# A change to a kernel

A Trainium2 kernel in raw Bass. Each change is traced through the code before it is run; then its result is given, and at the end why.

## The inputs

From the reference program:

~~~python
kernel_name = 'mk_adj_ffn_d1_adj_r2_cd6fce'
_drawn_inputs = setup_inputs
def setup_inputs(seed: int=0):
    np.random.seed(seed)
    _w = jnp.asarray
    def _rec_inputs():
        import jax
        import jax.numpy as jnp
        _gk = jax.random.key(seed)
        x = -0.0005207 + 1.001 * jax.random.normal(jax.random.fold_in(_gk, 1), (1354, 128), jnp.float32)
        _a = jax.random.bernoulli(jax.random.fold_in(_gk, 2), 0.0118168, (1354, 1354))
        adj = _a.astype(jnp.int32)
        return (x, adj)
    x, adj = _rec_inputs()
    def _L0_gnn_setup():
        import jax, jax.numpy as jnp
        import numpy as np
        NEG_INF = -9000000000000000.0
        key = jax.random.key(seed)
        k1, k2, k3 = jax.random.split(key, 3)
        N, D = (4096, 128)
        h = jax.random.normal(k1, (N, D), dtype=jnp.float32)
        adj = jax.random.randint(k2, (N, N), 0, 2, dtype=jnp.int32)
        a = jax.random.normal(k3, (2 * D, 1), dtype=jnp.float32) * 0.1
        return {'h': h, 'adj': adj, 'a': a}
    _L0_gnn_all = _L0_gnn_setup()
    _L0_gnn_in = {k: v for k, v in _L0_gnn_all.items() if k in ('a',)}
    del _L0_gnn_all
    def _L0_ffn_setup():
        import jax, jax.numpy as jnp
        import numpy as np
        D_IN, D_HID, D_OUT = (128, 256, 128)
        N_EXPERTS, TOP_K = (64, 2)
        B, S = (8, 2048)
        key = jax.random.key(seed)
        ks = jax.random.split(key, 8)
        scale_in = 1.0 / np.sqrt(D_IN)
        scale_hid = 1.0 / np.sqrt(D_HID)
        return {'x': jax.random.normal(ks[0], (B, S, D_IN), dtype=jnp.float32), 'Wr': jax.random.uniform(ks[1], (D_IN, N_EXPERTS), jnp.float32, -scale_in, scale_in), 'br': jax.random.uniform(ks[2], (N_EXPERTS,), jnp.float32, -scale_in, scale_in), 'W1': jax.random.uniform(ks[3], (N_EXPERTS, D_IN, D_HID), jnp.float32, -scale_in, scale_in), 'b1': jax.random.uniform(ks[4], (N_EXPERTS, D_HID), jnp.float32, -scale_in, scale_in), 'W2': jax.random.uniform(ks[5], (N_EXPERTS, D_HID, D_OUT), jnp.float32, -scale_hid, scale_hid), 'b2': jax.random.uniform(ks[6], (N_EXPERTS, D_OUT), jnp.float32, -scale_hid, scale_hid)}
    _L0_ffn_all = _L0_ffn_setup()
    _L0_ffn_in = {k: v for k, v in _L0_ffn_all.items() if k in ('Wr', 'br', 'W1', 'b1', 'W2', 'b2')}
    del _L0_ffn_all
    return {'x': x, 'adj': adj, 'L0_gnn_a': _L0_gnn_in['a'], 'L0_ffn_Wr': _L0_ffn_in['Wr'], 'L0_ffn_br': _L0_ffn_in['br'], 'L0_ffn_W1': _L0_ffn_in['W1'], 'L0_ffn_b1': _L0_ffn_in['b1'], 'L0_ffn_W2': _L0_ffn_in['W2'], 'L0_ffn_b2': _L0_ffn_in['b2']}
def setup_inputs(seed=0):
    import zlib
    import numpy as np
    out = dict(_drawn_inputs(seed))
    spreads = {}
    factors = {'L0_ffn_b1': 4.105}
    for name, (base, spread) in spreads.items():
        noise = np.random.default_rng([zlib.crc32(name.encode()), seed]).standard_normal(out[name].shape)
        drawn = base * np.exp(spread * noise) if base else spread * noise
        out[name] = jnp.asarray(drawn.astype(out[name].dtype))
    for name, factor in factors.items():
        out[name] = (out[name] * factor).astype(out[name].dtype)
    return out
~~~

## The kernel

This version passes the check below. Parts that the changes do not touch are left out, as marked.

~~~python
from contextlib import ExitStack
import concourse.bass as bass
from concourse import mybir
F32 = mybir.dt.float32
BF16 = mybir.dt.bfloat16
I32 = mybir.dt.int32
U32 = mybir.dt.uint32
ALU = mybir.AluOpType
ACT = mybir.ActivationFunctionType
AX_X = mybir.AxisListType.X
P = 128
BANK = 512
FILL = 12
FAR = 2.0 ** 60
ALPHA = 0.2
EPS = 1e-5
PAIR = 144
CAP = 96
TOP = PAIR - CAP
RING = 16
OUTS = 4
AHEAD = 30
ADJ = 4
SLOTS, TOK, TOP0, ROW, ROW_ALL = 128, 130, 131, 133, 139
class Steps:
    def __init__(self, eng, sem):
        self.eng, self.sem, self.n = eng, sem, 0
    def tick(self, ins):
        self.n += 1
        ins.then_inc(self.sem, 1)
        return self.n
    def after(self, n):
        self.eng.wait_ge(self.sem, n)
    def link(self, ins):
        self.after(self.tick(ins))
def gat_moe(nc, x, adj, a, Wr, br, W1, b1, W2, b2, out):
    N, D = x.shape
    E, _, H = W1.shape
    HC = H // P
    NT = -(-N // P)
    LAST = N - P * (NT - 1)
    NP = NT * P
    NCH = -(-NP // BANK)
    TPC = BANK // P
    JP = E // 2
    MT = JP * PAIR // P
    WPAIRS = AHEAD // 2
    assert D == P and H == 2 * P and NT == 11 and NCH == 3 and JP % RING == 0 and RING * PAIR % P == 0
    ctx = ExitStack()
    with ctx:
        def sb(name, shape, dt=F32):
            return ctx.enter_context(nc.sbuf_tensor(name, shape, dt))
        def sem(name):
            return ctx.enter_context(nc.semaphore(name))
        banks = [ctx.enter_context(nc.psum_tensor(f"bank{i}", [P, BANK], F32)) for i in range(8)]
        pt_bank, rank_bank, o_bank, xh2T_bank, c_bank = banks[0:3], banks[3], banks[4:6], banks[6], banks[7]
        y_bank, h_bank, x_bank, back_bank = banks[0:2], (banks[2], banks[6]), banks[4:6], (banks[7], banks[3])
        padded = nc.dram_tensor("padded_rows", [MT * P + NP, ROW], F32, kind="Internal").ap()
        y_dram = nc.dram_tensor("expert_rows", [2 * NP + MT * P, D], F32, kind="Internal").ap()
# ... lines 60 to 63 left out
        Wr_sb = sb("Wr_sb", [P, E])
        br_row = sb("br_row", [1, E])
# ... lines 66 to 68 left out
        before = sb("before", [P, P], BF16)
        ones_bf = sb("ones_bf", [P, P], BF16)
        ones_f = sb("ones_f", [P, P])
        iota_e = sb("iota_e", [P, E])
        slot_row = sb("slot_row", [P, MT])
        spare_row = sb("spare_row", [P, MT])
        idle_bf = sb("idle_bf", [P, BANK], BF16)
        first_slot = sb("first_slot", [1, E])
        next_slot = sb("next_slot", [1, 2, E])
        neg_half = sb("neg_half", [P, NT])
        bn = sb("bn", [P, NT, 6])
        mv = sb("mv", [P, NT, 2])
# ... lines 81 to 99 left out
        rows2 = sb("rows2", [P, NT, ROW_ALL])
        xh2T = sb("xh2T", [P, 2, P])
        idx8 = sb("idx8", [P, 2, 8], U32)
        oh = sb("oh", [P, NT, 2, E], BF16)
# ... lines 104 to 110 left out
        counts = sb("counts", [1, E])
# ... lines 112 to 131 left out
        xg = adj_sb.rearrange("p a j -> p (a j)").bitcast(F32)[:, 0:MT * ROW].rearrange("p (m c) -> p m c", c=ROW)
# ... lines 133 to 135 left out
        y2 = pT
# ... lines 137 to 176 left out
        logit_ps = sem("logit_ps")
        top_ready = sem("top_ready")
        zeros_ready = sem("zeros_ready")
        const_made = sem("const_made")
        tok_made = sem("tok_made")
        oh_ready = sem("oh_ready")
# ... lines 183 to 185 left out
        g_exp_ready = sem("g_exp_ready")
        rank_ps = sem("rank_ps")
        rank_read = sem("rank_read")
        slots_ready = sem("slots_ready")
        scattered = sem("scattered")
        odd_from_ready = sem("odd_from_ready")
        general_ready = sem("general_ready")
        xg_in = [sem(f"xg_in{i}") for i in range(4)]
# ... lines 194 to 200 left out
        yT_ready = sem("yT_ready")
# ... lines 202 to 209 left out
        g_hid = sem("g_hid")
        g_y_ps = sem("g_y_ps")
        g_add = sem("g_add")
        SUMS = [(0, 5), (5, NT - 1), (NT - 1, NT)]
        y2_in = [sem(f"y2_in{i}") for i in range(len(SUMS))]
        sums_done = [sem(f"sums_done{i}") for i in range(len(SUMS))]
        out_written = sem("out_written")
        dve_link = sem("dve_link")
        pool_link = sem("pool_link")
        passed = sem("passed")
        ZEROS = 5
        LOADS = 4
        CONSTANTS = 11
        BATCHES = ((0, 2), (2, 4)) + tuple((v, v + 1) for v in range(4, NT))
        PLACE_AT = {v1 + 2: b for b, (v0, v1) in enumerate(BATCHES)}
        SCATTER_FIRST = {10: (6,)}
        SCATTER_AT = {5: (0, 1), 7: (2, 3), 8: (4,), 9: (5,), 10: (7,), 11: (8,), 12: (9,), 13: (10,)}
        ON_DVE = 8
        GROUPS = ((0, 3), (3, 9), (9, 18), (18, MT))
        META_AT = {1: 0, 5: 1, 11: 2, 19: 3}
        def rows_of(t):
            return P if t < NT - 1 else LAST
        def chunk_tiles(c):
            return list(range(c * TPC, min((c + 1) * TPC, NT)))
        def has(u):
            return 0 <= u < NT
        def attention_steps(step):
            for t in range(-2, NT + 3):
                step(t, t % 2)
        def needs(eng, semaphore, value):
            if value > 0:
                eng.wait_ge(semaphore, value)
        def wait_apart(eng, semaphore, value):
            eng.wait_ge(semaphore, value)
            eng.sem_inc(passed, 1)
        def tiles3(buf, k, n):
            return buf[:, 0:k * P].rearrange("p (t c) -> p t c", c=P)[:, :, 0:n]
        def take_general(eng):
            eng.wait_ge(general_ready, 1)
            return eng.value_load(general_i[0:1, 0:1], min_val=0, max_val=1)
        def tiles_for(j):
            return -(-PAIR * (j + 1) // P)
        def last_pair_of(m):
            return (P * m + P - 1) // PAIR
        def tokens_at(e):
            return 0 if e < 0 else tiles_for(min(e // 2 + 1, JP - 1))
        def back_at(e):
            return sum(2 * last_pair_of(m) + 4 <= e for m in range(MT))
        def ring_col(j):
            return j % RING * PAIR
        def batch_of(v):
            return next(b for b, (v0, v1) in enumerate(BATCHES) if v0 <= v < v1)
        def group_of(m):
            return next(g for g, (m0, m1) in enumerate(GROUPS) if m0 <= m < m1)
        RT = RING * PAIR // P
        signed_slots = rank_bank[:, 0:2 * E].rearrange("p (g e) -> p g e", e=E)
        batch_counts = rank_bank[0:1, 2 * E:3 * E]
        block = ctx.enter_context(nc.Block())
        @block.sync
        def _(sp):
            for c in range(NCH):
# ... lines 271 to 273 left out
                if c == NCH - 1:
                    sp.dma_start(x_sb[0:LAST, NT - 1, :], x[P * (NT - 1):N, :]).then_inc(x_in[c], 16)
            for t in range(ADJ):
                sp.dma_start(adj_sb[:, t, :], adj[t * P:(t + 1) * P, :]).then_inc(adj_in[t], 16)
            def load_weights(slot, e0):
                sp.dma_start(w1_ring[:, 2 * slot:2 * slot + 2, :],
                             W1[e0:e0 + 2, :, :].rearrange("e p h -> p e h")).then_inc(w_in[slot], 16)
                sp.dma_start(w2_ring[:, 2 * slot:2 * slot + 2, :, :].rearrange("p e c d -> p (e c) d"),
                             W2[e0:e0 + 2, :, :].rearrange("e (c p) d -> p (e c) d", p=P)).then_inc(w_in[slot], 16)
# ... lines 283 to 285 left out
            def step(t, par):
                u = t + ADJ + 1
                if ADJ <= u < NT:
                    sp.wait_ge(low_ready, u - ADJ + 1)
                    n = rows_of(u)
                    sp.dma_start(adj_sb[0:n, u % ADJ, :], adj[u * P:u * P + n, :]).then_inc(adj_in[u % ADJ], 16)
                if 0 <= t < WPAIRS:
                    if t == AHEAD // 2 - 4:
                        sp.wait_ge(blank_out, 16)
                    load_weights(t, 2 * t)
            attention_steps(step)
            for k in range(NT + 3, WPAIRS):
                load_weights(k, 2 * k)
            sp.wait_ge(scattered, 16 * 2 * NT)
            for g, (m0, m1) in enumerate(GROUPS):
                sp.dma_start(xg[:, m0:m1, :], padded[m0 * P:m1 * P, :].rearrange("(m p) c -> p m c", p=P)
                             ).then_inc(xg_in[g], 16)
            general = take_general(sp)
            with sp.If(general > 0):
                for k in range(WPAIRS):
                    sp.wait_ge(w_in[k], 32)
                for g in range(len(GROUPS)):
                    sp.wait_ge(xg_in[g], 16)
                with sp.Fori(0, E // 2) as i:
                    for u in range(2):
# ... lines 311 to 317 left out
            with sp.Else():
                for j in range(WPAIRS, JP):
                    sp.wait_ge(y_ps, 2 * (j - WPAIRS) + 2)
                    load_weights(j % WPAIRS, 2 * j)
                for i in range(OUTS):
                    sp.wait_ge(y_out[i], 16 * MT // OUTS)
                for g, (t0, t1) in enumerate(SUMS):
                    n = rows_of(t0)
                    sp.dma_start(y2[0:n, 0, t0:t1, :], y_dram[0:NP, :].rearrange("(t p) d -> p t d", p=P)[0:n, t0:t1, :]
                                 ).then_inc(y2_in[g], 16)
            for g, (t0, t1) in enumerate(SUMS):
                sp.wait_ge(sums_done[g], 1)
                n = rows_of(t0)
                sp.dma_start(out[t0 * P:t0 * P + (t1 - t0 - 1) * P + n, :].rearrange("(t p) d -> p t d", p=n),
                             x1[0:n, t0:t1, :]).then_inc(out_written, 16)
            sp.wait_ge(out_written, 16 * len(SUMS))
        @block.gpsimd
        def _(pool):
# ... lines 336 to 343 left out
            for c in range(NCH):
# ... lines 345 to 347 left out
                pool.tensor_tensor(rstd[:, ts], ve[:, ts], neg_half[:, ts], ALU.pow).then_inc(rstd_ready, 1)
            pool.memset(ones_bf[:, :], 1.0).then_inc(const_made, 1)
            pool.memset(oh[:, NT - 1, :, :], 0.0).then_inc(const_made, 1)
            pool.memset(rows2[:, NT - 1, TOP0:ROW], 0.0).then_inc(const_made, 1)
            pool.iota(iota_e[:, :], [[1, E]], base=0, channel_multiplier=0,
                      allow_small_or_imprecise_dtypes=True).then_inc(const_made, 1)
            for slots in (first_slot[:, :], next_slot[:, 0, :]):
                by_pair = slots.rearrange("o (j k) -> o j k", k=2)
                pool.iota(by_pair[:, :, 0], [[PAIR, JP]], base=0, channel_multiplier=0,
                          allow_small_or_imprecise_dtypes=True).then_inc(const_made, 1)
                pool.iota(by_pair[:, :, 1], [[-PAIR, JP]], base=1 - PAIR, channel_multiplier=0,
                          allow_small_or_imprecise_dtypes=True).then_inc(const_made, 1)
            pool.iota(slot_row[:, :], [[P, MT]], base=0, channel_multiplier=1,
                      allow_small_or_imprecise_dtypes=True).then_inc(const_made, 1)
            pool.iota(spare_row[:, :], [[P, MT]], base=2 * NP, channel_multiplier=1,
                      allow_small_or_imprecise_dtypes=True).then_inc(const_made, 1)
            pool.iota(rows2[:, :, TOK], [[P, NT]], base=NP, channel_multiplier=1,
                      allow_small_or_imprecise_dtypes=True).then_inc(tok_made, 1)
            pool.wait_ge(const_made, CONSTANTS - 1)
            pool.affine_select(out=before[:, :], in_=ones_bf[:, :], compare_op=ALU.is_gt, fill=0.0, base=0,
                               pattern=[[1, P]], channel_multiplier=-1).then_inc(const_made, 1)
            def scatter(u):
                n = rows_of(u)
                pool.wait_ge(slots_ready, batch_of(u) + 1)
                for k in range(2):
                    pool.indirect_dma_start(padded, bass.IndirectOffsetOnAxis(ap=slots2[0:n, u, k:k + 1], axis=0),
                                            rows2[0:n, u, 0:ROW], None).then_inc(scattered, 16)
            def step(t, par):
                q = (par + 1) % 2
                for v in SCATTER_FIRST.get(t, ()):
                    scatter(v)
                if has(t - 1):
                    n = rows_of(t - 1)
                    pool.wait_ge(ve2_ready, t)
                    pool.tensor_tensor(rstd2[0:n, q:q + 1], ve2[0:n, q:q + 1], neg_half[0:n, 0:1],
                                       ALU.pow).then_inc(rstd2_ready, 1)
                    if t - 1 < ON_DVE:
                        pool.wait_ge(rstd2_ready, t)
                        pool.tensor_scalar(rows2[0:n, t - 1, 0:D], x1[0:n, t - 1, :], mv2[0:n, q, 0:1], rstd2[0:n, q:q + 1],
                                           ALU.subtract, ALU.mult).then_inc(xh2_ready, 1)
                for v in SCATTER_AT.get(t, ()):
                    if v == 0:
                        pool.wait_ge(blank_out, 16)
                        pool.wait_ge(tok_made, 1)
                    if v >= ON_DVE:
                        pool.wait_ge(xh2_ready, v + 1)
                    scatter(v)
# ... lines 395 to 404 left out
        def _(act):
# ... lines 406 to 415 left out
            def w2_copied(c):
                js = slice(c * BANK, min((c + 1) * BANK, N))
                act.wait_ge(w2bc_ps, c + 1)
                act.activation(aw2_bc[:, js], banks[3 + c][:, 0:js.stop - js.start], ACT.Copy,
                               scale=1.0 / FAR).then_inc(w2bc_ready[c], 1)
            def first_relu(c):
                js = slice(c * BANK, min((c + 1) * BANK, N))
                act.wait_ge(w2bc_ready[c], 1)
                return act.activation(relu_s[:, 0, js], aw2_bc[:, js], ACT.Relu, bias=w1s[:, 0:1], scale=(1.0 - ALPHA) / ALPHA)
# ... lines 425 to 431 left out
            def step(t, par):
                n = rows_of(t)
                q = (par + 1) % 2
                if has(t + 2) and t != -2:
                    m = rows_of(t + 2)
                    needs(act, z_ready, t + 1)
                    act.wait_ge(w1_ready, t + 3)
                    act.activation(relu_s[0:m, par, 0:N], aw2_bc[0:m, 0:N], ACT.Relu, bias=w1s[0:m, t + 2:t + 3],
                                   scale=(1.0 - ALPHA) / ALPHA).then_inc(relu_ready, 1)
                if has(t):
                    needs(act, o_ps, t - 1)
                    for c in range(NCH):
                        k = len(chunk_tiles(c))
                        act.wait_ge(pT_ps, 3 * t + c + 1)
                        act.copy(pT[:, par, c * TPC:c * TPC + k, 0:n], tiles3(pt_bank[c], k, n)).then_inc(pT_act, 1)
                if has(t - 2):
                    m = rows_of(t - 2)
                    act.wait_ge(xh2T_ps, t - 1)
                    act.copy(xh2T[:, par, 0:m], xh2T_bank[:, 0:m]).then_inc(xh2T_ready, 1)
                if has(t + 1):
                    m = rows_of(t + 1)
                    act.wait_ge(z_ready, t + 2)
                    act.activation(soft[0:m, q, 0:N], soft[0:m, q, 0:N], ACT.Exp, bias=zmin[0:m, q:q + 1],
                                   scale=-1.0).then_inc(p_ready, 1)
                if t == 0:
                    act.wait_ge(bT_ps, 1)
                    act.copy(b1T[:, :, :], c_bank[:, 0:HC * E].rearrange("p (c e) -> p c e", c=HC)).then_inc(bT_ready, 1)
                    act.copy(b2T[:, :], c_bank[:, HC * E:HC * E + E]).then_inc(bT_ready, 1)
            attention_steps(step)
            def tokens(m):
                r = m % RT
                act.wait_ge(xT_ps, m + 1)
                if m >= RT:
                    act.wait_ge(h_ps, 2 * last_pair_of(m - RT) + 2)
                act.copy(xT[:, r * P:(r + 1) * P], x_bank[m % 2][:, 0:P]).then_inc(xT_ready, 1)
            def rows(m):
                if m == GROUPS[group_of(m)][0]:
                    act.wait_ge(meta_ready, group_of(m) + 1)
                act.wait_ge(back_ps, m + 1)
                if m >= OUTS:
                    act.wait_ge(y_out[m % OUTS], 16 * (m // OUTS))
                act.activation(y_rows[:, m % OUTS, :], back_bank[m % 2][:, 0:D], ACT.Copy,
                               scale=gate[:, m:m + 1]).then_inc(rows_ready, 1)
            def gate_exponent(g):
                ms = slice(*GROUPS[g])
                act.wait_ge(diff_ready, g + 1)
                act.activation(ge[:, ms], diff[:, ms], ACT.Exp).then_inc(gexp_ready, 1)
# ... lines 479 to 486 left out
            with act.Else():
# ... lines 488 to 494 left out
                for i in range(OUTS):
                    act.wait_ge(y_out[i], 16 * MT // OUTS)
                for g, (t0, t1) in enumerate(SUMS):
                    n = rows_of(t0)
                    act.dma_start(y2[0:n, 1, t0:t1, :], y_dram[NP:2 * NP, :].rearrange("(t p) d -> p t d", p=P)[0:n, t0:t1, :]
                                  ).then_inc(y2_in[g], 16)
        @block.tensor
        def _(pe):
            def keep_clock(bank, n):
                for _ in range(n):
                    pe.matmul(bank[:, :], idle_bf[:, 0:P], idle_bf[:, :], start=True, stop=True)
# ... lines 506 to 508 left out
            def h_transposed(c):
                pe.wait_ge(h_ready, c + 1)
                for t in chunk_tiles(c):
                    last = pe.transpose(banks[c][:, t % TPC * P:(t % TPC + 1) * P], hx[:, t, 0:D], identf[:, :])
                last.then_inc(hT_ps, 1)
            def w2_broadcast(c):
                w = min(BANK, NP - c * BANK)
                pe.wait_ge(hT_ready, c + 1)
                pe.matmul(banks[3 + c][:, 0:w], a2_bc[:, :], hT[:, c * BANK:c * BANK + w],
                          start=True, stop=True).then_inc(w2bc_ps, 1)
# ... lines 519 to 527 left out
            for c in range(HC):
                pe.transpose(c_bank[:, c * E:(c + 1) * E], b1_sb[:, c * P:(c + 1) * P], identf[0:E, 0:E])
            pe.transpose(c_bank[:, HC * E:HC * E + E], b2_sb[:, :], identf[0:E, 0:E]).then_inc(bT_ps, 1)
            pe.wait_ge(zeros_ready, ZEROS)
            keep_clock(xh2T_bank, 10)
            def ranks(b):
                v0, v1 = BATCHES[b]
                if b == 0:
                    pe.wait_ge(const_made, CONSTANTS)
                needs(pe, rank_read, 2 * b)
                for v in range(v0, v1):
                    pe.matmul(signed_slots[:, v - v0, :], ones_f[0:1, :], next_slot[:, b % 2, :], start=True, stop=False)
                    if v == v0:
                        pe.wait_ge(oh_ready, b + 1)
                    for u in range(v0, v):
                        pe.matmul(signed_slots[:, v - v0, :], ones_bf[:, :], oh[:, u, 0, :], start=False, stop=False)
                        pe.matmul(signed_slots[:, v - v0, :], ones_bf[:, :], oh[:, u, 1, :], start=False, stop=False)
                    pe.matmul(signed_slots[:, v - v0, :], before[:, :], oh[:, v, 0, :], start=False, stop=False)
                    pe.matmul(signed_slots[:, v - v0, :], before[:, :], oh[:, v, 1, :], start=False, stop=True)
                for v in range(v0, v1):
                    pe.matmul(batch_counts, ones_bf[:, 0:1], oh[:, v, 0, :], start=(v == v0), stop=False)
                    last = pe.matmul(batch_counts, ones_bf[:, 0:1], oh[:, v, 1, :], start=False, stop=(v == v1 - 1))
                last.then_inc(rank_ps, 1)
            def step(t, par):
                n = rows_of(t)
                def transpose_p(c):
                    needs(pe, pT_act, 3 * t - 2 + c)
                    if c == 0:
                        if t == NT - 1:
                            keep_clock(pt_bank[0], 10)
                        pe.wait_ge(p_ready, t + 1)
                    for j in chunk_tiles(c):
                        o = j % TPC * P
                        last = pe.transpose(pt_bank[c][:, o:o + n], soft[0:n, par, j * P:(j + 1) * P], identf[0:n, 0:n])
                    last.then_inc(pT_ps, 1)
                def weigh(c):
                    pe.wait_ge(pT_act, 3 * t + 1 + c)
                    if c == 0:
                        needs(pe, mv2_ready, t - 1)
                    for j in chunk_tiles(c):
                        last = pe.matmul(o_bank[par][0:n, 0:D + 1], pT[:, par, j, 0:n], hx[:, j, :],
                                         start=(j == 0), stop=(j == NT - 1))
                    if c == NCH - 1:
                        last.then_inc(o_ps, 1)
                if has(t):
                    transpose_p(0)
                    transpose_p(1)
                if has(t - 2):
                    m = rows_of(t - 2)
                    pe.wait_ge(xh2_ready, t - 1)
                    needs(pe, xh2T_ready, t - 2)
                    pe.transpose(xh2T_bank[:, 0:m], rows2[0:m, t - 2, 0:D], identf[0:m, 0:m]).then_inc(xh2T_ps, 1)
                if has(t):
                    transpose_p(2)
                if has(t):
                    weigh(0)
                    weigh(1)
                if t in PLACE_AT:
                    ranks(PLACE_AT[t])
                if has(t - 2):
                    if t == 2:
                        pe.wait_ge(bT_ready, 2)
                    needs(pe, top_ready, t - 2)
                    pe.matmul(c_bank[0:m, 0:E], ones_f[0:1, 0:m], br_row[:, :], start=True, stop=False)
                    pe.wait_ge(xh2T_ready, t - 1)
                    pe.matmul(c_bank[0:m, 0:E], xh2T[:, par, 0:m], Wr_sb[:, :], start=False, stop=True).then_inc(logit_ps, 1)
                if has(t):
                    weigh(2)
            attention_steps(step)
            def tokens(m):
                g = group_of(m)
                if m == GROUPS[g][0]:
                    pe.wait_ge(xg_in[g], 16)
                needs(pe, xT_ready, m - 1)
                pe.transpose(x_bank[m % 2][:, 0:P], xg[:, m, 0:D], identf[:, :]).then_inc(xT_ps, 1)
            def first_layer(e):
                j, k = divmod(e, 2)
# ... lines 605 to 614 left out
            def second_layer(e):
                j, k = divmod(e, 2)
                s = j % WPAIRS * 2 + k
                pe.wait_ge(hid_ready, 2 * (e + 1))
                needs(pe, yT_ready, e - 1)
                for c in range(HC):
                    last = pe.matmul(y_bank[k][:, 0:CAP], w2_ring[:, s, c, :], hidden[:, e % 4, c, 0:CAP],
                                     start=(c == 0), stop=(c == HC - 1))
                last.then_inc(y_ps, 1)
            def back(m):
                r = m % RT
                pe.wait_ge(yT_ready, 2 * last_pair_of(m) + 2)
                needs(pe, rows_ready, m - 1)
                pe.transpose(back_bank[m % 2][:, 0:D], yT[:, r * P:(r + 1) * P], identf[:, :]).then_inc(back_ps, 1)
            general = take_general(pe)
            with pe.If(general > 0):
                for t in range(NT):
                    n = rows_of(t)
                    needs(pe, g_xT, t - 1)
                    pe.transpose(x_bank[t % 2][:, 0:n], rows2[0:n, t, 0:D], identf[0:n, 0:n]).then_inc(g_x_ps, 1)
                pe.wait_ge(g_xT, NT)
                pe.sem_inc(g_w_free, 2)
# ... lines 637 to 669 left out
        def _(dve):
# ... lines 671 to 681 left out
            def statistics(c):
                dve.wait_ge(x_in[c], 16 if c < NCH - 1 else 32)
                for t in chunk_tiles(c):
                    n = rows_of(t)
                    last = dve.bn_stats(bn[0:n, t, :], x_sb[0:n, t, :])
                link(last)
                for t in chunk_tiles(c):
                    n = rows_of(t)
                    last = dve.bn_aggr(mv[0:n, t, :], bn[0:n, t, :])
                last.then_inc(stats_ready, 1)
            def normalise(c):
                dve.wait_ge(rstd_ready, c + 1)
                for t in chunk_tiles(c):
                    n = rows_of(t)
                    last = dve.tensor_scalar(hx[0:n, t, 0:D], x_sb[0:n, t, :], mv[0:n, t, 0:1], rstd[0:n, t:t + 1],
                                             ALU.subtract, ALU.mult)
                last.then_inc(h_ready, 1)
# ... lines 699 to 709 left out
            def w1_terms_of(t):
                n = rows_of(t)
                if t >= 2:
                    dve.wait_ge(w1_ready, t - 1)
                dve.tensor_tensor_reduce(out=w1_terms[0:n, t % 2, :], in0=hx[0:n, t, 0:D], in1=a1_bc[0:n, :], scale=(1.0 - ALPHA) / FAR,
                                         scalar=0.0, op0=ALU.mult, op1=ALU.add, accum_out=w1s[0:n, t:t + 1]).then_inc(w1_ready, 1)
            def w2_copied(c):
                js = slice(c * BANK, min((c + 1) * BANK, N))
                dve.wait_ge(w2bc_ps, c + 1)
                dve.tensor_scalar(aw2_bc[:, js], banks[3 + c][:, 0:js.stop - js.start], 1.0 / FAR, None,
                                  ALU.mult).then_inc(w2bc_ready[c], 1)
            def choose(v):
                if v == 0:
                    dve.wait_ge(const_made, CONSTANTS)
                m = rows_of(v)
                dve.wait_ge(logit_ps, v + 1)
                top = rows2[0:m, v, TOP0:TOP0 + 8]
                link(dve.max(top, c_bank[0:m, 0:E]))
                dve.max_index(idx8[0:m, v % 2, :], top, c_bank[0:m, 0:E]).then_inc(top_ready, 1)
                v0, v1 = BATCHES[batch_of(v)]
                if v == v1 - 1:
                    g = v1 - v0
                    dve.wait_ge(top_ready, v1)
                    dve.tensor_tensor(oh[0:m, v0:v1, :, :], iota_e[0:m, :].unsqueeze(1).unsqueeze(1).to_broadcast([m, g, 2, E]),
                                      idx8[0:m, v0 % 2:v0 % 2 + g, 0:2].unsqueeze(3).to_broadcast([m, g, 2, E]),
                                      ALU.is_equal).then_inc(oh_ready, 1)
            def place(b):
                v0, v1 = BATCHES[b]
                m, g = rows_of(v0), v1 - v0
                dve.wait_ge(rank_ps, b + 1)
                dve.tensor_tensor(next_slot[:, (b + 1) % 2, :], next_slot[:, b % 2, :], batch_counts, ALU.add).then_inc(rank_read, 1)
                dve.tensor_tensor(picked[0:m, 0:g, :, :], oh[0:m, v0:v1, :, :],
                                  signed_slots[0:m, 0:g, :].unsqueeze(2).to_broadcast([m, g, 2, E]), ALU.mult).then_inc(rank_read, 1)
                dve.wait_ge(rank_read, 2 * b + 2)
                link(dve.tensor_reduce(signed[0:m, 0:g, :], picked[0:m, 0:g, :, :], AX_X, ALU.add))
                dve.scalar_tensor_tensor(slots2[0:m, v0:v1, :], signed[0:m, 0:g, :], -1.0, signed[0:m, 0:g, :],
                                         ALU.mult, ALU.max).then_inc(slots_ready, 1)
            def softmax_pass(t, q):
                m = rows_of(t)
                dve.wait_ge(low_ready, t + 1)
                dve.wait_ge(relu_ready, t + 1)
                needs(dve, pT_ps, 3 * (t - 1))
                dve.tensor_tensor_reduce(out=soft[0:m, q, 0:N], in0=relu_s[0:m, q, 0:N], in1=low[0:m, q, :],
                                         scale=-FAR, scalar=3e38, op0=ALU.add, op1=ALU.min,
                                         accum_out=zmin[0:m, q:q + 1]).then_inc(z_ready, 1)
            def attended(t, q):
                u = rows_of(t)
                dve.wait_ge(o_ps, t + 1)
                link(dve.reciprocal(rden[0:u, q:q + 1], o_bank[q][0:u, D:D + 1]))
                link(dve.scalar_tensor_tensor(x1[0:u, t, :], o_bank[q][0:u, 0:D], rden[0:u, q:q + 1],
                                              x_sb[0:u, t, :], ALU.mult, ALU.add))
                link(dve.bn_stats(bn2[0:u, q, :], x1[0:u, t, :]))
                dve.bn_aggr(mv2[0:u, q, :], bn2[0:u, q, :]).then_inc(mv2_ready, 1)
                dve.wait_ge(mv2_ready, t + 1)
                dve.tensor_scalar(ve2[0:u, q:q + 1], mv2[0:u, q, 1:2], EPS, None, ALU.add).then_inc(ve2_ready, 1)
            def masked(t, par):
                m = rows_of(t)
                dve.wait_ge(adj_in[t % ADJ], 16 * (t // ADJ + 1))
                needs(dve, z_ready, t - 1)
                for js in [slice(c * BANK, min((c + 1) * BANK, N)) for c in range(NCH)] if t == 0 else [slice(0, N)]:
                    if t == 0:
                        dve.wait_ge(w2bc_ready[js.start // BANK], 1)
                    last = dve.scalar_tensor_tensor(low[0:m, par, js], adj_sb[0:m, t % ADJ, js], 0.0, aw2_bc[0:m, js],
                                                    ALU.is_le, ALU.subtract, reverse1=True)
                last.then_inc(low_ready, 1)
            def normalised(t, q):
                u = rows_of(t)
                dve.wait_ge(rstd2_ready, t + 1)
                dve.tensor_scalar(rows2[0:u, t, 0:D], x1[0:u, t, :], mv2[0:u, q, 0:1], rstd2[0:u, q:q + 1],
                                  ALU.subtract, ALU.mult).then_inc(xh2_ready, 1)
            def step(t, par):
                q = (par + 1) % 2
                if t == -2:
                    for u in range(3):
                        w1_terms_of(u)
                    w2_copied(1)
                if has(t - 1) and t > 1:
                    attended(t - 1, q)
                if has(t - 3) and t <= NT - 1:
                    choose(t - 3)
                if has(t + 1):
                    softmax_pass(t + 1, q)
                if t == 1:
                    attended(0, q)
                if has(t + 2):
                    masked(t + 2, par)
                if t == -1:
                    for u in range(3, 7):
                        w1_terms_of(u)
                if t == 0:
                    for u in range(7, NT):
                        w1_terms_of(u)
                if has(t - 1) and ON_DVE <= t - 1 < NT - 1:
                    normalised(t - 1, q)
                if t in PLACE_AT:
                    place(PLACE_AT[t])
                if t == NT:
                    normalised(NT - 1, q)
                if has(t - 2) and t >= NT - 1:
                    choose(t - 2)
            attention_steps(step)
            link(dve.tensor_tensor(counts[:, :], next_slot[:, len(BATCHES) % 2, :], first_slot[:, :], ALU.subtract))
            by_pair = counts[:, :].rearrange("o (j k) -> o j k", k=2)
            dve.tensor_scalar(odd_from_i[:, :], by_pair[:, :, 0], float(TOP), None, ALU.max).then_inc(odd_from_ready, 1)
            steps.tick(dve.tensor_scalar(guard[:, 0:E], counts[:, :], -float(CAP), None, ALU.add))
            link(dve.scalar_tensor_tensor(guard[:, E:E + JP], by_pair[:, :, 0], -float(PAIR), by_pair[:, :, 1], ALU.add, ALU.add))
            link(dve.tensor_reduce(most[:, :], guard[:, :], AX_X, ALU.max))
            dve.tensor_scalar(general_i[:, :], most[:, :], 0.0, None, ALU.is_gt).then_inc(general_ready, 1)
            def difference(g):
                ms = slice(*GROUPS[g])
                dve.wait_ge(xg_in[g], 16)
                dve.tensor_tensor(diff[:, ms], xg[:, ms, TOP0 + 1], xg[:, ms, TOP0], ALU.subtract).then_inc(diff_ready, 1)
            def meta(g):
                ms = slice(*GROUPS[g])
                link(dve.tensor_tensor(first_choice[:, ms], xg_slot0[:, ms], slot_row[:, ms], ALU.is_equal))
                steps.tick(dve.scalar_tensor_tensor(dst_f[:, ms], first_choice[:, ms], -float(NP), xg[:, ms, TOK], ALU.mult, ALU.add))
                steps.tick(dve.scalar_tensor_tensor(dst_empty[:, ms], xg[:, ms, TOK], 0.0, spare_row[:, ms], ALU.is_equal, ALU.mult))
                dve.wait_ge(gexp_ready, g + 1)
                link(dve.tensor_scalar(gden[:, ms], ge[:, ms], 1.0, None, ALU.add))
                steps.tick(dve.tensor_tensor(part[:, ms], ge[:, ms], first_choice[:, ms], ALU.max))
                link(dve.reciprocal(share[:, ms], gden[:, ms]))
                steps.tick(dve.tensor_tensor(dst_i[:, ms], dst_f[:, ms], dst_empty[:, ms], ALU.add))
                dve.tensor_tensor(gate[:, ms], share[:, ms], part[:, ms], ALU.mult).then_inc(meta_ready, 1)
            def bias_relu(e):
                for c in range(HC):
                    dve.tensor_scalar(hidden[:, e % 4, c, 0:CAP], h_bank[e % 2][:, c * CAP:(c + 1) * CAP],
                                      b1T[:, c, e:e + 1], 0.0, ALU.add, ALU.max).then_inc(hid_ready, 1)
# ... lines 837 to 903 left out
_INS = ['x', 'adj', 'L0_gnn_a', 'L0_ffn_Wr', 'L0_ffn_br', 'L0_ffn_W1', 'L0_ffn_b1', 'L0_ffn_W2', 'L0_ffn_b2']
def kernel(**inputs):
# ... lines 906 to 911 left out
    for name in _INS:
        v = _np.ascontiguousarray(inputs[name])
        arrays[f"in_{name}_dram"] = v
        args.append(nc.dram_tensor(f"in_{name}_dram", v.shape, _mybir.dt.from_np(v.dtype), kind="ExternalInput").ap())
    shape = tuple(inputs["x"].shape)
    args.append(nc.dram_tensor("out_0_dram", shape, _mybir.dt.float32, kind="ExternalOutput").ap())
# ... lines 918 to 921 left out
~~~

## The check

Each version is built for the chip and then run in the instruction-level simulator with its race detector on. The run must end, and the outputs must be finite and agree with the reference within bounds. A version can fail by a data race, a semaphore race, a deadlock, NaN or inf, wrong values, a read of memory that it has not written, or a refusal by the build. The simulator fills memory that was never written with NaN and refuses most reads of bytes that still belong to an earlier tile. The race detector takes semaphore waits and drains, with what follows from them, as order. Queue order serves between TensorE's matmuls and transposes, except in the row-tile case below; on another engine it does not order a compute instruction's write after an earlier compute instruction's read, whatever the distance. It also counts as data races, when nothing orders them, two engines on one PSUM bank and 32-partition quadrant, reads included; two matmuls from different row tiles of one tiling mode into one bank and quadrant; and two Pool instructions in which different Q7 cores both read or both write the same 16 partitions, the cores being counted from each operand's start partition. A wait on an engine's compute instruction covers its earlier compute instructions. Most reads of SBUF or PSUM bytes last written under another tensor's name are refused, padding included.

## Change 1, to the kernel above

~~~diff
--- before.py
+++ after.py
@@ -74,7 +74,6 @@
         spare_row = sb("spare_row", [P, MT])
         idle_bf = sb("idle_bf", [P, BANK], BF16)
         first_slot = sb("first_slot", [1, E])
-        next_slot = sb("next_slot", [1, 2, E])
         neg_half = sb("neg_half", [P, NT])
         bn = sb("bn", [P, NT, 6])
         mv = sb("mv", [P, NT, 2])
@@ -186,6 +185,7 @@
         g_exp_ready = sem("g_exp_ready")
         rank_ps = sem("rank_ps")
         rank_read = sem("rank_read")
+        counts_ps = sem("counts_ps")
         slots_ready = sem("slots_ready")
         scattered = sem("scattered")
         odd_from_ready = sem("odd_from_ready")
@@ -210,7 +210,7 @@
         g_hid = sem("g_hid")
         g_y_ps = sem("g_y_ps")
         g_add = sem("g_add")
-        SUMS = [(0, 5), (5, NT - 1), (NT - 1, NT)]
+        SUMS = [(0, 4), (4, 8), (8, NT - 1), (NT - 1, NT)]
         y2_in = [sem(f"y2_in{i}") for i in range(len(SUMS))]
         sums_done = [sem(f"sums_done{i}") for i in range(len(SUMS))]
         out_written = sem("out_written")
@@ -219,13 +219,12 @@
         passed = sem("passed")
         ZEROS = 5
         LOADS = 4
-        CONSTANTS = 11
-        BATCHES = ((0, 2), (2, 4)) + tuple((v, v + 1) for v in range(4, NT))
+        CONSTANTS = 9
+        BATCHES = ((0, 2), (2, 4), (4, 6)) + tuple((v, v + 1) for v in range(6, NT))
         PLACE_AT = {v1 + 2: b for b, (v0, v1) in enumerate(BATCHES)}
-        SCATTER_FIRST = {10: (6,)}
-        SCATTER_AT = {5: (0, 1), 7: (2, 3), 8: (4,), 9: (5,), 10: (7,), 11: (8,), 12: (9,), 13: (10,)}
-        ON_DVE = 8
-        GROUPS = ((0, 3), (3, 9), (9, 18), (18, MT))
+        SCATTER_AT = {5: (0, 1), 7: (2, 3), 9: (4, 5), 10: (6, 7), 11: (8,), 12: (9,), 13: (10,)}
+        ON_DVE = 6
+        GROUPS = ((0, 2), (2, 6), (6, 15), (15, MT))
         META_AT = {1: 0, 5: 1, 11: 2, 19: 3}
         def rows_of(t):
             return P if t < NT - 1 else LAST
@@ -253,8 +252,11 @@
             return (P * m + P - 1) // PAIR
         def tokens_at(e):
             return 0 if e < 0 else tiles_for(min(e // 2 + 1, JP - 1))
+        def merges_for(m):
+            j = last_pair_of(m)
+            return 2 * j + (1 if P * (m + 1) - PAIR * j <= TOP else 2)
         def back_at(e):
-            return sum(2 * last_pair_of(m) + 4 <= e for m in range(MT))
+            return sum(merges_for(m) + 2 <= e for m in range(MT))
         def ring_col(j):
             return j % RING * PAIR
         def batch_of(v):
@@ -263,7 +265,8 @@
             return next(g for g, (m0, m1) in enumerate(GROUPS) if m0 <= m < m1)
         RT = RING * PAIR // P
         signed_slots = rank_bank[:, 0:2 * E].rearrange("p (g e) -> p g e", e=E)
-        batch_counts = rank_bank[0:1, 2 * E:3 * E]
+        logits = (c_bank[:, 0:E], c_bank[:, E:2 * E])
+        all_counts = rank_bank[0:1, 2 * E:3 * E]
         block = ctx.enter_context(nc.Block())
         @block.sync
         def _(sp):
@@ -297,7 +300,8 @@
             for k in range(NT + 3, WPAIRS):
                 load_weights(k, 2 * k)
             sp.wait_ge(scattered, 16 * 2 * NT)
-            for g, (m0, m1) in enumerate(GROUPS):
+            for g in (0, 2):
+                m0, m1 = GROUPS[g]
                 sp.dma_start(xg[:, m0:m1, :], padded[m0 * P:m1 * P, :].rearrange("(m p) c -> p m c", p=P)
                              ).then_inc(xg_in[g], 16)
             general = take_general(sp)
@@ -323,7 +327,7 @@
                     sp.wait_ge(y_out[i], 16 * MT // OUTS)
                 for g, (t0, t1) in enumerate(SUMS):
                     n = rows_of(t0)
-                    sp.dma_start(y2[0:n, 0, t0:t1, :], y_dram[0:NP, :].rearrange("(t p) d -> p t d", p=P)[0:n, t0:t1, :]
+                    sp.dma_start(y2[0:n, 0, t0:t1, :], y_dram[0:NP, :].rearrange("(p t) d -> p t d", p=P)[0:n, t0:t1, :]
                                  ).then_inc(y2_in[g], 16)
             for g, (t0, t1) in enumerate(SUMS):
                 sp.wait_ge(sums_done[g], 1)
@@ -351,17 +355,16 @@
             pool.memset(rows2[:, NT - 1, TOP0:ROW], 0.0).then_inc(const_made, 1)
             pool.iota(iota_e[:, :], [[1, E]], base=0, channel_multiplier=0,
                       allow_small_or_imprecise_dtypes=True).then_inc(const_made, 1)
-            for slots in (first_slot[:, :], next_slot[:, 0, :]):
-                by_pair = slots.rearrange("o (j k) -> o j k", k=2)
-                pool.iota(by_pair[:, :, 0], [[PAIR, JP]], base=0, channel_multiplier=0,
-                          allow_small_or_imprecise_dtypes=True).then_inc(const_made, 1)
-                pool.iota(by_pair[:, :, 1], [[-PAIR, JP]], base=1 - PAIR, channel_multiplier=0,
-                          allow_small_or_imprecise_dtypes=True).then_inc(const_made, 1)
+            by_pair = first_slot[:, :].rearrange("o (j k) -> o j k", k=2)
+            pool.iota(by_pair[:, :, 0], [[PAIR, JP]], base=0, channel_multiplier=0,
+                      allow_small_or_imprecise_dtypes=True).then_inc(const_made, 1)
+            pool.iota(by_pair[:, :, 1], [[-PAIR, JP]], base=1 - PAIR, channel_multiplier=0,
+                      allow_small_or_imprecise_dtypes=True).then_inc(const_made, 1)
             pool.iota(slot_row[:, :], [[P, MT]], base=0, channel_multiplier=1,
                       allow_small_or_imprecise_dtypes=True).then_inc(const_made, 1)
             pool.iota(spare_row[:, :], [[P, MT]], base=2 * NP, channel_multiplier=1,
                       allow_small_or_imprecise_dtypes=True).then_inc(const_made, 1)
-            pool.iota(rows2[:, :, TOK], [[P, NT]], base=NP, channel_multiplier=1,
+            pool.iota(rows2[:, :, TOK], [[1, NT]], base=NP, channel_multiplier=NT,
                       allow_small_or_imprecise_dtypes=True).then_inc(tok_made, 1)
             pool.wait_ge(const_made, CONSTANTS - 1)
             pool.affine_select(out=before[:, :], in_=ones_bf[:, :], compare_op=ALU.is_gt, fill=0.0, base=0,
@@ -374,8 +377,6 @@
                                             rows2[0:n, u, 0:ROW], None).then_inc(scattered, 16)
             def step(t, par):
                 q = (par + 1) % 2
-                for v in SCATTER_FIRST.get(t, ()):
-                    scatter(v)
                 if has(t - 1):
                     n = rows_of(t - 1)
                     pool.wait_ge(ve2_ready, t)
@@ -458,6 +459,11 @@
                     act.copy(b1T[:, :, :], c_bank[:, 0:HC * E].rearrange("p (c e) -> p c e", c=HC)).then_inc(bT_ready, 1)
                     act.copy(b2T[:, :], c_bank[:, HC * E:HC * E + E]).then_inc(bT_ready, 1)
             attention_steps(step)
+            act.wait_ge(scattered, 16 * 2 * NT)
+            for g in (1, 3):
+                m0, m1 = GROUPS[g]
+                act.dma_start(xg[:, m0:m1, :], padded[m0 * P:m1 * P, :].rearrange("(m p) c -> p m c", p=P)
+                              ).then_inc(xg_in[g], 16)
             def tokens(m):
                 r = m % RT
                 act.wait_ge(xT_ps, m + 1)
@@ -496,7 +502,7 @@
                     act.wait_ge(y_out[i], 16 * MT // OUTS)
                 for g, (t0, t1) in enumerate(SUMS):
                     n = rows_of(t0)
-                    act.dma_start(y2[0:n, 1, t0:t1, :], y_dram[NP:2 * NP, :].rearrange("(t p) d -> p t d", p=P)[0:n, t0:t1, :]
+                    act.dma_start(y2[0:n, 1, t0:t1, :], y_dram[NP:2 * NP, :].rearrange("(p t) d -> p t d", p=P)[0:n, t0:t1, :]
                                   ).then_inc(y2_in[g], 16)
         @block.tensor
         def _(pe):
@@ -530,31 +536,38 @@
             pe.transpose(c_bank[:, HC * E:HC * E + E], b2_sb[:, :], identf[0:E, 0:E]).then_inc(bT_ps, 1)
             pe.wait_ge(zeros_ready, ZEROS)
             keep_clock(xh2T_bank, 10)
-            def ranks(b):
+            def ranks_ahead(b):
                 v0, v1 = BATCHES[b]
                 if b == 0:
                     pe.wait_ge(const_made, CONSTANTS)
-                needs(pe, rank_read, 2 * b)
+                needs(pe, rank_read, b)
+                pe.matmul(signed_slots[:, 0, :], ones_f[0:1, :], first_slot[:, :], start=True, stop=False)
+                for u in range(v0):
+                    for k in range(2):
+                        pe.matmul(signed_slots[:, 0, :], ones_bf[:, :], oh[:, u, k, :], start=False, stop=False)
+            def ranks(b):
+                v0, v1 = BATCHES[b]
+                pe.wait_ge(oh_ready, b + 1)
                 for v in range(v0, v1):
-                    pe.matmul(signed_slots[:, v - v0, :], ones_f[0:1, :], next_slot[:, b % 2, :], start=True, stop=False)
-                    if v == v0:
-                        pe.wait_ge(oh_ready, b + 1)
-                    for u in range(v0, v):
-                        pe.matmul(signed_slots[:, v - v0, :], ones_bf[:, :], oh[:, u, 0, :], start=False, stop=False)
-                        pe.matmul(signed_slots[:, v - v0, :], ones_bf[:, :], oh[:, u, 1, :], start=False, stop=False)
+                    if v > v0:
+                        pe.matmul(signed_slots[:, v - v0, :], ones_f[0:1, :], first_slot[:, :], start=True, stop=False)
+                        for u in range(v):
+                            for k in range(2):
+                                pe.matmul(signed_slots[:, v - v0, :], ones_bf[:, :], oh[:, u, k, :], start=False, stop=False)
                     pe.matmul(signed_slots[:, v - v0, :], before[:, :], oh[:, v, 0, :], start=False, stop=False)
-                    pe.matmul(signed_slots[:, v - v0, :], before[:, :], oh[:, v, 1, :], start=False, stop=True)
-                for v in range(v0, v1):
-                    pe.matmul(batch_counts, ones_bf[:, 0:1], oh[:, v, 0, :], start=(v == v0), stop=False)
-                    last = pe.matmul(batch_counts, ones_bf[:, 0:1], oh[:, v, 1, :], start=False, stop=(v == v1 - 1))
+                    last = pe.matmul(signed_slots[:, v - v0, :], before[:, :], oh[:, v, 1, :], start=False, stop=True)
                 last.then_inc(rank_ps, 1)
+            def count_all():
+                for v in range(NT):
+                    for k in range(2):
+                        last = pe.matmul(all_counts, ones_bf[:, 0:1], oh[:, v, k, :], start=(v == 0 and k == 0),
+                                         stop=(v == NT - 1 and k == 1))
+                last.then_inc(counts_ps, 1)
             def step(t, par):
                 n = rows_of(t)
                 def transpose_p(c):
                     needs(pe, pT_act, 3 * t - 2 + c)
                     if c == 0:
-                        if t == NT - 1:
-                            keep_clock(pt_bank[0], 10)
                         pe.wait_ge(p_ready, t + 1)
                     for j in chunk_tiles(c):
                         o = j % TPC * P
@@ -569,31 +582,47 @@
                                          start=(j == 0), stop=(j == NT - 1))
                     if c == NCH - 1:
                         last.then_inc(o_ps, 1)
-                if has(t):
-                    transpose_p(0)
-                    transpose_p(1)
-                if has(t - 2):
+                def row_transposed():
                     m = rows_of(t - 2)
                     pe.wait_ge(xh2_ready, t - 1)
                     needs(pe, xh2T_ready, t - 2)
                     pe.transpose(xh2T_bank[:, 0:m], rows2[0:m, t - 2, 0:D], identf[0:m, 0:m]).then_inc(xh2T_ps, 1)
-                if has(t):
-                    transpose_p(2)
-                if has(t):
-                    weigh(0)
-                    weigh(1)
-                if t in PLACE_AT:
-                    ranks(PLACE_AT[t])
-                if has(t - 2):
+                def logits_ahead():
+                    m = rows_of(t - 2)
                     if t == 2:
                         pe.wait_ge(bT_ready, 2)
-                    needs(pe, top_ready, t - 2)
-                    pe.matmul(c_bank[0:m, 0:E], ones_f[0:1, 0:m], br_row[:, :], start=True, stop=False)
+                    needs(pe, top_ready, t - 3)
+                    pe.matmul(logits[par][0:m, :], ones_f[0:1, 0:m], br_row[:, :], start=True, stop=False)
+                def logits_of_tile():
+                    m = rows_of(t - 2)
                     pe.wait_ge(xh2T_ready, t - 1)
-                    pe.matmul(c_bank[0:m, 0:E], xh2T[:, par, 0:m], Wr_sb[:, :], start=False, stop=True).then_inc(logit_ps, 1)
+                    pe.matmul(logits[par][0:m, :], xh2T[:, par, 0:m], Wr_sb[:, :], start=False, stop=True).then_inc(logit_ps, 1)
                 if has(t):
+                    transpose_p(0)
+                    transpose_p(1)
+                    if has(t - 2):
+                        row_transposed()
+                    transpose_p(2)
+                    weigh(0)
+                    if t in PLACE_AT:
+                        ranks_ahead(PLACE_AT[t])
+                    weigh(1)
+                    if t in PLACE_AT:
+                        ranks(PLACE_AT[t])
+                    if has(t - 2):
+                        logits_ahead()
+                        logits_of_tile()
                     weigh(2)
+                elif t >= NT:
+                    ranks_ahead(PLACE_AT[t])
+                    if has(t - 2):
+                        logits_ahead()
+                        row_transposed()
+                    ranks(PLACE_AT[t])
+                    if has(t - 2):
+                        logits_of_tile()
             attention_steps(step)
+            count_all()
             def tokens(m):
                 g = group_of(m)
                 if m == GROUPS[g][0]:
@@ -623,7 +652,7 @@
                 last.then_inc(y_ps, 1)
             def back(m):
                 r = m % RT
-                pe.wait_ge(yT_ready, 2 * last_pair_of(m) + 2)
+                pe.wait_ge(yT_ready, merges_for(m))
                 needs(pe, rows_ready, m - 1)
                 pe.transpose(back_bank[m % 2][:, 0:D], yT[:, r * P:(r + 1) * P], identf[:, :]).then_inc(back_ps, 1)
             general = take_general(pe)
@@ -724,8 +753,8 @@
                 m = rows_of(v)
                 dve.wait_ge(logit_ps, v + 1)
                 top = rows2[0:m, v, TOP0:TOP0 + 8]
-                link(dve.max(top, c_bank[0:m, 0:E]))
-                dve.max_index(idx8[0:m, v % 2, :], top, c_bank[0:m, 0:E]).then_inc(top_ready, 1)
+                link(dve.max(top, logits[v % 2][0:m, :]))
+                dve.max_index(idx8[0:m, v % 2, :], top, logits[v % 2][0:m, :]).then_inc(top_ready, 1)
                 v0, v1 = BATCHES[batch_of(v)]
                 if v == v1 - 1:
                     g = v1 - v0
@@ -737,10 +766,9 @@
                 v0, v1 = BATCHES[b]
                 m, g = rows_of(v0), v1 - v0
                 dve.wait_ge(rank_ps, b + 1)
-                dve.tensor_tensor(next_slot[:, (b + 1) % 2, :], next_slot[:, b % 2, :], batch_counts, ALU.add).then_inc(rank_read, 1)
                 dve.tensor_tensor(picked[0:m, 0:g, :, :], oh[0:m, v0:v1, :, :],
                                   signed_slots[0:m, 0:g, :].unsqueeze(2).to_broadcast([m, g, 2, E]), ALU.mult).then_inc(rank_read, 1)
-                dve.wait_ge(rank_read, 2 * b + 2)
+                dve.wait_ge(rank_read, b + 1)
                 link(dve.tensor_reduce(signed[0:m, 0:g, :], picked[0:m, 0:g, :, :], AX_X, ALU.add))
                 dve.scalar_tensor_tensor(slots2[0:m, v0:v1, :], signed[0:m, 0:g, :], -1.0, signed[0:m, 0:g, :],
                                          ALU.mult, ALU.max).then_inc(slots_ready, 1)
@@ -799,7 +827,7 @@
                 if t == 0:
                     for u in range(7, NT):
                         w1_terms_of(u)
-                if has(t - 1) and ON_DVE <= t - 1 < NT - 1:
+                if ON_DVE <= t - 1 < NT - 2:
                     normalised(t - 1, q)
                 if t in PLACE_AT:
                     place(PLACE_AT[t])
@@ -807,8 +835,11 @@
                     normalised(NT - 1, q)
                 if has(t - 2) and t >= NT - 1:
                     choose(t - 2)
+                if t == NT - 1:
+                    normalised(NT - 2, q)
             attention_steps(step)
-            link(dve.tensor_tensor(counts[:, :], next_slot[:, len(BATCHES) % 2, :], first_slot[:, :], ALU.subtract))
+            dve.wait_ge(counts_ps, 1)
+            link(dve.tensor_copy(counts[:, :], all_counts))
             by_pair = counts[:, :].rearrange("o (j k) -> o j k", k=2)
             dve.tensor_scalar(odd_from_i[:, :], by_pair[:, :, 0], float(TOP), None, ALU.max).then_inc(odd_from_ready, 1)
             steps.tick(dve.tensor_scalar(guard[:, 0:E], counts[:, :], -float(CAP), None, ALU.add))
~~~

### Trace

1. Hunks in diff order.
   - `next_slot` is dropped, `counts_ps` added, `SUMS` becomes four groups.
   - `CONSTANTS` 11→9; `BATCHES`, the scatter schedule, `ON_DVE` and `GROUPS` change.
   - `merges_for` changes `back_at` and the wait in `back`.
   - `logits` is two 64-column halves of `c_bank`; `all_counts` is `rank_bank` columns 128:192 of partition 0.
   - SP and ACT split the `xg` loads. `y_dram` views and the `TOK` iota become partition-major.
   - PE: `ranks` is split into `ranks_ahead` and `ranks`; `count_all` is added; `step` is reordered; `top_ready` is needed at `t - 3` instead of `t - 2`; a `keep_clock` goes.
   - DVE: `choose` reads `logits[v % 2]`, `place` loses the running sum, `normalised` moves, `counts` copies `all_counts`.

2. Constants. The Pool increments are three memsets, `iota_e`, two `first_slot` iotas, `slot_row` and `spare_row`: 8. The wait before `affine_select` is `CONSTANTS - 1` = 8, and that instruction makes 9. `tok_made` is separate. The count agrees.

3. Batches. E=64, NT=11, and there are eight batches: (0,2),(2,4),(4,6),(6,7)…(10,11). `PLACE_AT` has keys 4,6,8,9,10,11,12,13, so `PLACE_AT[t]` exists for every t >= 11. `place(b)` now ticks `rank_read` once, so `needs(pe, rank_read, b)` covers the reads of batch b-1. In `ranks_ahead(b)` the one-hots `u < v0` were covered by the earlier `oh_ready` wait for b. That ordering holds.

4. Does a second `start=True` in `rank_bank` destroy an open sum? For batch 0, slot 0 receives `first_slot` in `ranks_ahead` and both `before` products in `ranks`. Only then does v=1 open slot 1. Slot 0 is complete and only its bits are cleared, since the Trainium skill's PSUM page says `first_mm` clears bits over the bank and leaves data. For b=3, all `oh` of tiles 0..5 are added ahead and tile 6 afterwards. The sums equal the former running offsets, with the signs carried by `first_slot`. Values hold.

5. Tokens and outputs. `TOK` becomes NP + 11p + t, and `y_dram` as `(p t) d` puts token (p,t) at 11p + t. NP = 1408 = 128*11, so the two agree. The last `SUMS` group reads 74 partitions, the rows of tile 10. Each load still increments its own `y2_in[g]`.

6. `xg` loads: SP issues groups 0 and 2, ACT groups 1 and 3. Both wait for `scattered` at 352 = 16*2*11, the total from 11 scatters of two DMAs. Groups (0,2),(2,6),(6,15),(15,MT) partition the tiles, and each semaphore gets 16 once.

7. `normalised`: Pool serves tiles 0..5, DVE tiles 6..8 at t=7..9, then tile 9 at the end of step 10 and tile 10 at step 11. At step 10, q=1 matches `attended(9, 1)`. PE at t=11 needs `xh2_ready` 10, from DVE step 10, whose `choose(8)` needs `logit_ps` 9 from PE step 10. No cycle. Pool at step 10 raises `rstd2_ready` before scattering 6 and 7, which need `slots_ready` 5 from `place(4)` in DVE step 10. No cycle there either.

8. `merges_for`: for m=0, j=0, and 128 - 0 > 48 gives 2. For m=1, j=1 and 256 - 144 = 112 gives 4. For m=7, j=7 and 1024 - 1008 = 16 gives 15, one merge of that pair. Whether the first merge writes the first 48 columns depends on `merge`, which is left out; no verdict rests on it.

9. Logits. Both halves lie in `c_bank`, `banks[7]`, one 2 KiB bank, on the same partitions. Is a PE write to one half ordered after the DVE read of the other? Take t=3. PE runs `needs(pe, top_ready, t - 3)`, which is 0 and so no wait, then `pe.matmul(logits[par][0:m, :], ones_f[0:1, 0:m], br_row[:, :], start=True, stop=False)` into columns 64:128. DVE step 3 runs `choose(0)`: `dve.max(top, logits[0])` and `dve.max_index`, reading columns 0:64 after `logit_ps` 1.

10. Could another wait of PE at t=3 imply `choose(0)`? 3 is not in `PLACE_AT`, so no `oh_ready` wait occurs.
    - `p_ready` 4 comes from `softmax_pass(3)` in DVE step 2.
    - `xh2_ready` 2 comes from Pool after `attended(1)`, DVE step 2.
    - `mv2_ready` 2 is also `attended(1)`.
    - `pT_act` 11 comes from ACT, whose step-3 Relu needs `z_ready` 4, again DVE step 2.
    
    `choose(0)` is later, in DVE step 3. In the other direction, `choose(0)` waits only for PE work of step 2. Nothing orders the pair. In the printed former code `needs(pe, top_ready, t - 2)` gave 1, which closed it.

11. Middle and last trips. At t=9, `ranks(3)` waits for `oh_ready` 4, after `choose(6)`, before `logits_ahead`, so that trip is ordered. At t=11, `logits_ahead` comes before `ranks(5)` and needs only `top_ready` 8. `rank_read` 5 comes from `place(4)`, which precedes `choose(8)` in DVE step 10. So the write for tile 9 also meets the read of tile 8 unordered. The Trainium skill's PSUM page says a synchronisation guard must go by bank and quadrant, not address; disjoint columns still collide.

12. `count_all`. After `ranks(7)` at t=13 ticks `rank_ps` to 8, PE immediately writes `all_counts` in `rank_bank`, partition 0, with no wait on `rank_read`. DVE `place(7)` reads `signed_slots` in that bank after `rank_ps` 8. The last `rank_read` wait PE has taken is 7. This is a second unordered pair on one bank and quadrant 0. The old code issued the counts before `rank_ps`, which avoided it. The later `counts_ps` wait protects only the read of the counts.

13. Weighing: constants, totals, layouts and schedules close. Two bank conflicts stay open by construction: `c_bank` at t=3 (again at t=5, 7, 11, 12 by the same pattern) and `rank_bank` at the end. The first is met early, and the missing edge does not depend on values. A data race on a PSUM bank is forecast; the values themselves would probably have been right.

Verdict before the run: it fails with a data race (chance of passing: 4 in 100).

### Result

The version failed with a data race.

~~~text
PsumBankConflict: PSUM bank conflict (core 0): PE WRITE(bank7) and the earlier DVE READ(bank7) both use PSUM bank 7, partitions 0-31, and nothing orders them: the earlier instruction is DVE instruction #96 and engine PE is only synchronized with DVE instructions through #88.
Prior Instruction I-2834 : DVE MaxIndex wait:S[dve_link]>=13 out=[dt.uint32@idx8_set:[[16, 128], [1, 8]]] in=[dt.float32@rows2_set+131:[[1529, 128], [1, 8]], dt.float32@bank7_set:[[512, 128], [1, 64]]]  update:S[top_ready]++1
Current Instruction I-1168 :  PE Matmult out=[dt.float32@bank7_set+64:[[512, 128], [1, 64]]] in=[dt.float32@br_row_set:[[64, 1], [1, 64]], dt.float32@ones_f_set:[[128, 1], [1, 128]]] start_tensor_calc=True stop_tensor_calc=False tile_size=(32, 128) tile_position=(0, 0) 
~~~

## Trying a fix

Steps 9 and 10 found it: I-1168 writes `bank7` columns 64:128, I-2834 is `max_index` (#96), and PE knows DVE only through #88. The guard must return to `t - 2`, since both halves share `bank7`. Step 12's twin in `rank_bank` needs `rank_read` 8 before `count_all`.

~~~diff
--- before.py
+++ after.py
@@ -592,5 +592,5 @@
                     if t == 2:
                         pe.wait_ge(bT_ready, 2)
-                    needs(pe, top_ready, t - 3)
+                    needs(pe, top_ready, t - 2)
                     pe.matmul(logits[par][0:m, :], ones_f[0:1, 0:m], br_row[:, :], start=True, stop=False)
                 def logits_of_tile():
@@ -623,4 +623,5 @@
                         logits_of_tile()
             attention_steps(step)
+            pe.wait_ge(rank_read, len(BATCHES))
             count_all()
             def tokens(m):
~~~

Each logits write now follows `choose(t - 3)`, and the counts follow the last `picked` read. Neither wait closes a cycle: `choose(8)` at DVE step 10 needs only PE step 10, `choose(9)` only PE step 11, and `place(7)` needs `rank_ps` 8, already ticked. The risk left is in unseen code: the merges behind `merges_for`, the sums over four `SUMS` groups, and the general branch with the new row layout. Chance of passing: 84 in 100.

The patched version passed the check.

The pass confirms that the patched order satisfies the check; it was not run on a chip. The patch cures both faults, though no run tested the `count_all` wait alone. The alternating `logits` halves no longer buffer anything, so that overlap is given up. "the last `picked` read": `rank_read` 8 comes from the instruction that writes `picked` and reads `signed_slots`. "only PE step 11": `choose(9)` also queues behind `normalised(10)`, which needs `rstd2_ready` 11 from Pool.

## Why change 1 failed

The deciding rule is the bank and 32-partition quadrant, stated by the check and by the Trainium skill's PSUM page. Before the change, `needs(pe, top_ready, t - 2)` and counts issued ahead of the `rank_ps` tick protected these lines.

A run on a chip could go wrong: colliding readers mostly get wrong data, even at disjoint columns. Whether these two instructions would overlap in time on a chip is not run.

The trace in hindsight. The forecast was right, and steps 9 and 10 decided it. Recounted, `CONSTANTS` 9, eight batches, 352 scatter increments, `merges_for` 2, 4 and 15, and the unordered trips t=5, 7, 11 and 12 hold. Step 13's "values themselves would probably have been right" was a guess, and on a chip the PSUM page speaks against it for reads that collide. Step 8 leaves open what the left-out `merge` does. The second fault, step 12's `count_all` against `place(7)`, was not reached by the failing run; it follows from the code. The patched version closes it with a wait for `rank_read` 8, and its pass does not show by itself that the wait was needed.

To carry over. When a change splits a PSUM bank between uses, loosens a wait or moves an instruction past a semaphore tick, check that every access of one engine to that bank and quadrant is still ordered, before or after, against every access of another engine there, whatever the columns.
